# A change to a kernel

A Trainium2 kernel in raw Bass. Each change is traced through the code before it is run; then its result is given, and at the end why.

## The inputs

The reference program's inputs, by name, type and shape:

~~~text
x: float32 [3125, 256]
src: int32 [103125]
dst: int32 [103125]
edge_attr_20: float32 [103125, 20]
edge_weight: float32 [103125]
edge_weight_n2: float32 [103125]
L0_gnn_W: float32 [4, 256, 64]
L0_gnn_att_src: float32 [4, 64]
L0_gnn_att_dst: float32 [4, 64]
L0_gnn_bias: float32 [256]
L1_gnn_Wf1: float32 [20, 256]
L1_gnn_bf1: float32 [256]
L1_gnn_Wf2: float32 [256, 256]
L1_gnn_bf2: float32 [256]
L1_gnn_Wu1: float32 [256, 256]
L1_gnn_bu1: float32 [256]
L1_gnn_Wu2: float32 [256, 256]
L1_gnn_bu2: float32 [256]
L1_gnn_gamma: float32 [256]
L1_gnn_beta: float32 [256]
L2_gnn_gamma: float32 [256]
L2_gnn_beta: float32 [256]
L2_gnn_W_in: float32 [256, 256]
L2_gnn_b_in: float32 [256]
L2_gnn_W_out: float32 [256, 256]
L2_gnn_b_out: float32 [256]
L2_gnn_W_x2i: float32 [512, 512]
L2_gnn_b_x2i: float32 [512]
L2_gnn_W_h2h: float32 [256, 512]
L3_gnn_W_g1: float32 [256, 32]
L3_gnn_as_g1: float32 [32]
L3_gnn_ad_g1: float32 [32]
L3_gnn_b_g1: float32 [32]
L3_gnn_W_g2: float32 [32, 32]
L3_gnn_as_g2: float32 [32]
L3_gnn_ad_g2: float32 [32]
L3_gnn_b_g2: float32 [32]
L3_gnn_W_gf: float32 [32, 32]
L3_gnn_b_gf: float32 [32]
L3_gnn_W_m1: float32 [256, 64]
L3_gnn_b_m1: float32 [64]
L3_gnn_g_m1: float32 [64]
L3_gnn_be_m1: float32 [64]
L3_gnn_W_m2: float32 [64, 64]
L3_gnn_b_m2: float32 [64]
L3_gnn_g_m2: float32 [64]
L3_gnn_be_m2: float32 [64]
L3_gnn_W_m3: float32 [64, 32]
L3_gnn_b_m3: float32 [32]
L3_gnn_g_m3: float32 [32]
L3_gnn_be_m3: float32 [32]
L3_gnn_W_f: float32 [32, 256]
L3_gnn_b_f: float32 [256]
~~~

## The kernel

This version passes the check below. Parts that the changes do not touch are left out, as marked.

~~~python
from contextlib import ExitStack
import concourse.bass as bass
from concourse import mybir
F32 = mybir.dt.float32
BF16 = mybir.dt.bfloat16
F16 = mybir.dt.float16
I32 = mybir.dt.int32
ALU = mybir.AluOpType
ACT = mybir.ActivationFunctionType
AX = mybir.AxisListType.X
N = 3125
E = 103125
D = 256
P = 125
NT = N // P
LANES = 128
EC = 806
TAIL = E - (LANES - 1) * EC
EP, NQ = 816, 204
# ... lines 20 to 26 left out
assert EC - TAIL <= LANES
NB = NT * NT
CT_G = 12
# ... lines 30 to 34 left out
HEADS, FH = 4, 64
G3 = 32
HID, LAT = 64, 32
NSL = 5
NNI = NT // NSL
EPS = 1e-5
BIG = 1e30
SLOPE = 0.2
ROUND = 12582912.0
C_S, C_D, C_W, C_OW, C_REC = 0, 1, 2, 3, 4
QP = 12
S_IDX, S_LO, S_W, S_REC = D, D + 1, D + 2, D + 4
A_PART = (0, 0, 0, 1, 1, 2)
W_PART = (0, 1, 2, 0, 1, 0)
RK = len(A_PART) * (RB + 1)
NW = 5
# ... lines 51 to 57 stand in the diff
GE_C = TG * SLOTS
S2_G = -(-EC // TG)
S2_EARLY = 16 * SLOTS
assert S2_EARLY <= 4 * NT + 7 - SLOTS
S2_LATE = S2_G - 24 * SLOTS
def skewed(eng, turns, slots, stages, tail=0):
    deepest = max(lag for _, lag in stages)
    assert deepest < slots
# ... lines 66 to 87 left out
def gnn_kernel(nc, x, src, dst, edge_attr_20, edge_weight, edge_weight_n2, w, out):
    ctx = ExitStack()
    with ctx:
# ... lines 91 to 105 left out
        d_as = dram("src_scores", (HEADS * NT, P))
# ... lines 107 to 117 left out
        arena = sb("arena", [LANES, AR])
        def view(off, rows, n):
            assert off + n <= AR, (off, n)
            return arena[0:rows, off:off + n]
# ... lines 122 to 144 left out
        o_rec = o_e + 12 * EP
        pos_c = col(3).bitcast(I32).rearrange("p (j q) -> p j q", q=4)
        rec_c = view(o_rec, LANES, EC * C_REC).rearrange("p (e c) -> p e c", c=C_REC)
# ... lines 148 to 150 left out
        assert 1000 + NQ * 8 <= o_e - o_sd
        h1 = view(0, LANES, NT * HEADS * (FH + 1)).rearrange("p (i h f) -> p i h f", h=HEADS, f=FH + 1)
        o_b = NT * HEADS * (FH + 1)
        xs0 = view(o_b, P, NT * D).rearrange("p (i f) -> p i f", f=D)
        o_aux = o_b + NT * D
# ... lines 156 to 174 left out
        wf1 = view(o_wt + 3 * D + 4 * G3, RB + 1, 2 * D).rearrange("p (n f) -> p n f", n=2)
        assert o_wt + 5 * D + 4 * G3 <= o_e + 6 * EP, (o_wt, o_e)
        assert o_wt + 5 * D + 4 * G3 <= o_e + 3 * EP
# ... lines 178 to 188 stand in the diff
        o_tab = o_wt + 5 * D + 4 * G3
        assert o_stage + 3 * PAIRS * P <= o_tab
        tables = view(o_tab, 1, TAB).bitcast(I32)
# ... lines 192 to 200 left out
        assert o_diag <= o_e + 3 * EP
        tjunk = view(o_e + 4 * EP, LANES, NB)
        o_ohw = o_diag + HALF
        ohw = view(o_ohw, LANES, 4 * CT_G * P).rearrange("p (r j a k) -> p r j a k", r=2, j=CT_G, a=2)
# ... lines 205 to 215 stand in the diff
        o_x = o_c + AB
        xs = view(o_x, P, NT * D).rearrange("p (i f) -> p i f", f=D)
# ... lines 218 to 220 left out
        assert o_t + 9 * WD <= o_rec, (o_t + 9 * WD, o_rec)
# ... lines 222 to 224 left out
        r0T = view(0, LANES, 2 * N).rearrange("p (c n) -> p c n", c=2)
        r1T = view(o_r1, LANES, 2 * N).rearrange("p (c n) -> p c n", c=2)
# ... lines 227 to 236 left out
        assert T1 * C_REC + NB <= NT * D
        tables_w = view(o_oh + 2 * F_T * P, 1, TAB).bitcast(I32)
        assert o_oh + 2 * F_T * P + TAB <= o_x
# ... lines 240 to 275 left out
        oring = view(0, P, NSL * D).rearrange("p (s f) -> p s f", s=NSL)
# ... lines 277 to 280 left out
        idn = sb("idn", [LANES, LANES])
        idnb = sb("idnb", [LANES, LANES], BF16)
# ... lines 283 to 288 left out
        neg1, big1 = sb("neg1", [LANES, 1]), sb("big1", [LANES, 1])
# ... lines 290 to 306 left out
        mx = sb("mx", [P, NT, HEADS])
        amx = sb("amx", [P, NT, HEADS])
# ... lines 309 to 321 left out
        TOT = 60
# ... lines 323 to 334 left out
        assert o_w[0] <= 8 * D
# ... lines 336 to 340 left out
        bias0, bias_io, bg = sb("bias0", [P, D]), sb("bias_io", [P, 2 * D]), sb("bg", [P, 2, G3])
        cols = sb("cols", [LANES, 16])
# ... lines 343 to 348 stand in the diff
            return ps[2 + sl % 3]
        def third_at(sl):
# ... lines 351 to 357 left out
        W_RUN = (512 - LANES) // CT_G
        run_w = ps[7][:, LANES:512]
        IN_RUN = 512 // CT_G
        def weights_at(n):
            return 512 * (4 + n // IN_RUN) + CT_G * (n % IN_RUN)
        s = {n: sem(n) for n in """zeroed r_dve r_pe cleared consts in_edges in_ew in_x filled blank_c blank_s w_small w_more w_next  ln_stats link   go pool_go
             cnt_ready prefix_ready sorted_s att_ready parts_in
             r_built r_turn r_tcp r_cnt r_same r_relu r_red      r_end
             q_rec q_part q_sp q_dk q_mm q_mul q_red q_pos  ends_out ends_in tab_made tab_out tab_in
# ... lines 367 to 373 stand in the diff
             wb_oh wb_mm wb_free wb_ev
             table_ready a_mm a_cp""".split()}
        st_c = [sem(f"st_c{n}") for n in range(5)]
        st_w = [sem(f"st_w{n}") for n in range(3)]
        ctl = [sem(f"ct_ld{n}") for n in range(4)]
# ... lines 379 to 386 left out
        def nsem(name):
            if name[1:].isdigit():
                assert int(name[1:]) in NODE[name[0]], name
                return node[name[0]]
            if name not in slot_sem:
                slot_sem[name] = sem(name)
            return slot_sem[name]
        def nbase(name):
            return sum(NT * NODE_RATE.get(f"{name[0]}{k}", 1) for k in NODE[name[0]] if k < int(name[1:]))
        def nwait(eng, name, it, sl, back=0, c=0):
# ... lines 397 to 401 left out
            eng.wait_ge(nsem(name), nbase(name) + r * NSL * it + r * (sl - back) + (c or r))
        def all_tiles(eng, name):
            eng.wait_ge(nsem(name), nbase(name) + NT * NODE_RATE.get(name, 1))
# ... lines 405 to 410 left out
        def tiles(eng, *stages):
            skewed(eng, NNI, NSL, stages)
        def rows_of(i):
            return bass.ds(P * i, P)
        def flat(ap):
            return ap.rearrange("p a f -> p (a f)")
        def tile_no(it, sl):
            return NSL * it + sl
        def by_node(ap):
            return ap.rearrange("(i p) f -> p i f", p=P)
        def turn_wait(eng, semaphore, rate, slots, it, sl, back=0, c=0, base_=0):
# ... lines 422 to 426 left out
        Q_CUT = (0, 4, 24, 60, 96, 132, 168, NQ)
        Q_BATCH = len(Q_CUT) - 1
        FILTERS = EP // GE_C
        GROUPS = NB // PAIRS
        def by_pool(g):
            return g < S2_EARLY or g >= S2_LATE
        def ring_done(sl):
            return 16 * sum(by_pool(k) + min(TG, EC - TG * k) for k in range(sl, S2_G, SLOTS))
# ... lines 435 to 441 stand in the diff
        CT_USE = dict(maxima=(NT, 2), gat0=(NW * NT, 3), sums=(4 * NT, 3), gat1=(NW * NT, 4), gat2=(NW * NT, 4))
        def wait_counts(eng, stage_, q):
# ... lines 444 to 449 left out
            eng.wait_ge(ctl[r], 16 * (earlier + q // CT_USE[stage_][1] + 1))
# ... lines 451 to 462 left out
        def wload(to, frm):
            W_LOADS.append((to, frm))
        def wmore(to, frm):
            W_MORE.append((to, frm))
        def wlate(to, frm):
            W_LATE.append((to, frm))
# ... lines 469 to 509 left out
        def _(sp):
            def by_lane(to, frm, semaphore):
# ... lines 512 to 514 left out
                sp.dma_start(to[127:128, 0:TAIL], frm[(LANES - 1) * EC:E].unsqueeze(0)).then_inc(semaphore, 16)
# ... lines 516 to 523 left out
            for to, frm in W_LOADS:
                sp.dma_start(to, frm).then_inc(s["w_small"], 16)
# ... lines 526 to 534 left out
            for to, frm in W_MORE:
                sp.dma_start(to, frm).then_inc(s["w_more"], 16)
# ... lines 537 to 540 left out
            sp.dma_start(d_as, rows_t[:, 0, :]).then_inc(s["as_out"], 16)
            sp.wait_ge(s["cleared"], 3)
            sp.wait_ge(s["ends_in"], 16)
            sp.dma_start(ends_b, d_ends.rearrange("s d -> (s d)").partition_broadcast(LANES)).then_inc(s["ends_in"], 16)
# ... lines 545 to 570 left out
            for to, frm in W_LATE:
                sp.dma_start(to, frm).then_inc(s["w_next"], 16)
            sp.wait_ge(s["tab_out"], 32)
            sp.dma_start(tables, d_tab).then_inc(s["tab_in"], 16)
            sp.wait_ge(s["as_out"], 16)
            sp.wait_ge(s["scattered_c"], 16 * EC)
            for n in range(12):
# ... lines 578 to 584 stand in the diff
                sp.dma_start(ring_s[:, g % SLOTS, :, :], vf[:, TG * g:TG * (g + 1), :]).then_inc(fst[g % SLOTS], 16)
            def terms_out(n, rows):
                sp.wait_ge(s["ab_copied"], sum(1 if g["H"] == 1 else 2 for g in GAT[:n + 1]))
# ... lines 588 to 593 left out
            def terms_in(n, wn):
# ... lines 595 to 598 left out
                sp.dma_start(g["ab"][wn % 2], v.partition_broadcast(LANES)).then_inc(ab_in[wn % 2], 16)
            def attention_loads(n):
                g = GAT[n]
                for q in range(NW * NT):
# ... lines 603 to 610 left out
                    sp.dma_start(g["ct"][:, r, :], v_ct[:, b, WD * wn:WD * (wn + 1)]).then_inc(ctl[r], 16)
                    if n == 0 and wn == NW - 1 and b == 4:
                        sp.wait_ge(s["g_pre"], (NW - 1) * NT * HEADS)
                        for a, b_ in lanes_of(P):
# ... lines 615 to 621 stand in the diff
                sp.wait_ge(ringed[sl], ring_done(sl))
            all_tiles(sp, "a1")
            for a, b in lanes_of(P):
# ... lines 625 to 636 left out
            for n in range(12):
                cut = slice(n * (T1 // 12), (n + 1) * (T1 // 12))
                sp.dma_start(pay_w.rearrange("p c t -> p t c")[:, cut, :], vc[:, cut, :]).then_inc(s["cb_pay"], 16)
# ... lines 640 to 644 left out
            for r in range(3):
                sp.wait_ge(st_w[r], 16 * len(range(r, GROUPS, 3)))
# ... lines 647 to 653 left out
            for q in range(4 * NT):
# ... lines 655 to 659 left out
                sp.dma_start(a_ring[q % 3][:, 0:n], (v_in, v_out)[way][:, b, a0:a0 + n]).then_inc(ctl[q % 3], 16)
            for n in (1, 2):
                sp.wait_ge(s["as_copied"], n + 1)
                sp.dma_start(d_as[0:NT, :], rows_t[0:NT, 0, :]).then_inc(s["as_out"], 16)
                sp.wait_ge(s["as_out"], 16 * (n + 1))
                sp.dma_start(as3, d_as[0:NT, :].rearrange("i p -> (i p)").partition_broadcast(LANES))\
                  .then_inc(s["as_in"], 16)
# ... lines 667 to 670 left out
                        sp.dma_start(mask3[a:b, i % 4, :], masks[P * i + a:P * i + b, :]).then_inc(mask_in[i % 4], 16)
                terms_out(n, 2 * NT)
                attention_loads(n)
# ... lines 674 to 683 stand in the diff
            done = [0]
            def settle(ins):
                done[0] += 1
# ... lines 687 to 693 left out
            G.memset(idn[:, :], 0.0)
# ... lines 695 to 699 left out
            settle(G.affine_select(out=idn[:, :], in_=idn[:, :], compare_op=ALU.not_equal, fill=1.0,
# ... lines 701 to 771 left out
        def _(act):
            A = nc.scalar.activation
# ... lines 774 to 776 left out
            def turn_copies(g):
                act.wait_ge(s["r_turn"], 2 * g + 1)
                A(flat(sqt[:, 4 * g:4 * g + 4, :]), ps[0], ACT.Copy).then_inc(s["r_tcp"], 1)
# ... lines 780 to 782 left out
                A(flat(dqt[:, g % 3, :, :]), ps[1], ACT.Copy).then_inc(s["r_tcp"], 1)
                act.wait_ge(s["r_cnt"], g + 1)
                A(flat(bt[:, 1 + 4 * g:5 + 4 * g, :]), ps[2 + g % 2][:, 0:4 * NT], ACT.Copy).then_inc(s["r_tcp"], 1)
            def shared(g):
                for z in range(4 * g, 4 * g + 4):
# ... lines 788 to 790 left out
                    A(flat(same[:, z % 3, :, :]), ps[4 + z % 4], ACT.Relu, bias=neg1[:, :]).then_inc(s["r_relu"], 1)
# ... lines 792 to 796 left out
            for n in range(NQ // QP):
# ... lines 798 to 800 left out
                for q in range(4):
                    quarter = slice(32 * q, 32 * (q + 1))
                    A(spread[quarter, n % 2, :, q, :], parts[quarter, n % 2, :, :, :].rearrange("p j k d -> p j (k d)"),
                      ACT.Copy).then_inc(s["q_sp"], 1)
            def normalised(it, sl, to, rows=None):
                i = tile_no(it, sl)
                return A(to, flat((xs if rows is None else rows)[:, bass.ds(i, 1), :]), ACT.Relu,
                         bias=lnb[:, bass.ds(i, 1)], scale=lrstd[:, bass.ds(i, 1)])
            def to_ring(name, freed_by, rows=None):
                def stage_(it, sl):
                    nwait(act, freed_by, it, sl, back=NSL)
                    normalised(it, sl, hs[:, sl, :], rows).then_inc(nsem(name), 1)
                return stage_
            def norm_ready(name, ap):
                wait_once(act, "variance", name)
                A(ap, ap, ACT.Sqrt).then_inc(once["deviation"], 1)
                wait_once(act, "norm", name)
            def table0(it, sl):
# ... lines 819 to 822 left out
                A(flat(asd[0:P, i, :]), ps[3 + sl][0:P, D:TABW], ACT.Copy).then_inc(nsem("o0"), 1)
# ... lines 824 to 827 left out
            A(rows_t[:, 0, :], ps[0][0:HEADS * NT, 0:P], ACT.Copy).then_inc(s["as_copied"], 1)
            act.wait_ge(s["cleared"], 3)
            def attr_copy(it, sl):
                turn_wait(act, s["f_turned"], 1, SLOTS, it, sl)
                turn_wait(act, s["f_hidden"], 1, SLOTS, it, sl, back=2)
                A(rT[:, sl % 2, :], ps[4][0:RK, :], ACT.Copy).then_inc(s["f_tcopied"], 1)
            def silu(it, sl):
# ... lines 835 to 837 left out
                A(hidT[:, sl % 2, 1, :], ps[6], ACT.Silu).then_inc(s["f_act"], 1)
# ... lines 839 to 855 left out
            def begin_counts(m):
                two = [n for n in (2 * m, 2 * m + 1) if n < NB and n % (NT + 1) == 0]
                if not two:
                    A(ps[m % 4], zero1[:, :].to_broadcast([LANES, 512]), ACT.Copy).then_inc(s["cb_free"], 2)
                    return
                for n in (2 * m, 2 * m + 1):
                    frm = diag if n in two else zero1[:, :].to_broadcast([LANES, HALF])
                    last = A(ps[m % 4][:, HALF * (n % 2):HALF * (n % 2 + 1)], frm, ACT.Copy)
                last.then_inc(s["cb_free"], 2)
            def begin_weights(m):
                A(ps[m % 4], zero1[:, :].to_broadcast([LANES, 512]), ACT.Copy).then_inc(s["wb_free"], 2)
            def store_counts(g):
                blk, d0 = divmod(PAIRS * g, NT)
                cut, to = slice(PAIRS * (g % 3), PAIRS * (g % 3 + 1)), slice(P * d0, P * (d0 + PAIRS))
                for v, frm in ((v_ct, stage_c), (v_in, stage_in)):
                    act.dma_start(v[:, blk, to], frm[:, cut, :].rearrange("p b k -> p (b k)")).then_inc(st_c[g % 3], 16)
# ... lines 872 to 875 left out
            def sums_out(ends_, mm, taken, stored_on, each, begin, store, parts):
# ... lines 877 to 879 left out
                for m in range(twos):
# ... lines 881 to 884 left out
                    for n in range(a, z):
                        if n % PAIRS == 0 and n // PAIRS >= 3:
                            act.wait_ge(stored_on[n // PAIRS % 3], 16 * each * (n // PAIRS // 3))
# ... lines 888 to 890 left out
                    for u, v, b in [(a_, z_, 0)] if a_ < z_ else [(a_, a_ + 1, 0), (0, z_, 1)]:
                        for to, c, width in parts:
                            last = A(to[:, u:v, :], sums[:, b:b + v - u, c:c + width], ACT.Copy)
# ... lines 894 to 902 left out
                while stored < GROUPS:
                    store(stored)
                    stored += 1
# ... lines 906 to 932 stand in the diff
                act.wait_ge(s["as_out"], 16 * (n + 1))
                for k in range(2 if n == 0 else 1):
                    rows = HEADS * NT if n == 0 else 2 * NT
                    act.wait_ge(s["ab_turned"], n + 1)
                    A(rows_t[0:rows, k, :], ps[k][0:rows, 0:P], ACT.Copy).then_inc(s["ab_copied"], 1)
            def attention(n):
                g = GAT[n]
                H, F = g["H"], g["F"]
                mm0, out0 = g_steps[n], 2 * NW * sum(x_["H"] for x_ in GAT[:n])
                def scores(q):
                    wn, rest = divmod(q, NT * H)
                    b, h_ = divmod(rest, H)
                    act.wait_ge(s["g_pre"], mm0 + q + 1)
                    one = asd[:, b, h_:h_ + 1] if n == 0 else h3[:, b, G3 + 1:G3 + 2]
                    A(g["e1"][:, q % g["RE"], :], g["e1"][:, q % g["RE"], :], ACT.Exp, bias=one).then_inc(s["g_exp"], 1)
                def sums_out(q):
                    wn, rest = divmod(q, NT * H)
                    b, h_ = divmod(rest, H)
# ... lines 951 to 953 left out
                    for c, (a, z) in enumerate(WCUT):
                        to = g["outT"][0:F + 1, h_, :] if n == 0 else g["outT"][0:F + 1, :]
                        A(to[:, WD * wn + a:WD * wn + z], ps[gat_bank(n, wn, h_, c)][0:F + 1, 0:z - a], ACT.Copy)\
# ... lines 957 to 964 left out
            def h1_(it, sl):
                normalised(it, sl, flat(r1[:, bass.ds(tile_no(it, sl), 1), :])).then_inc(nsem("a1"), 1)
# ... lines 967 to 973 left out
            def agg(it, sl):
                nwait(act, "t2", it, sl, back=NSL)
                A(hs[:, sl, :], flat(r0[:, bass.ds(tile_no(it, sl), 1), :]), ACT.Copy).then_inc(nsem("a2"), 1)
            def silu_u(it, sl):
# ... lines 978 to 980 left out
                A(gu[:, sl, 1, :], second_at(sl)[:, P:2 * P], ACT.Silu, bias=cols[:, 1:2]).then_inc(nsem("b2"), 1)
            def bias_u(it, sl):
                nwait(act, "q2", it, sl)
                for c in range(2):
                    last = A(r1T[:, c, rows_of(tile_no(it, sl))], third_at(sl)[:, c * P:(c + 1) * P], ACT.Identity,
                             bias=cols[:, 2 + c:3 + c])
                last.then_inc(nsem("y2"), 1)
            act.wait_ge(s["e_add"], NG)
            tiles(act, (agg, 0), (silu_u, 2), (bias_u, 3))
            def affine(name, source, freed_by):
                def stage_(it, sl):
                    for f in freed_by:
                        nwait(act, f, it, sl, back=NSL)
                    for c in range(2):
                        last = A(tT[:, sl, c, :], source[:, c, rows_of(tile_no(it, sl))], ACT.Identity,
                                 bias=bsh[:, c:c + 1], scale=bsc[:, c:c + 1])
                    last.then_inc(nsem(name), 1)
# ... lines 998 to 1012 left out
            def gates(it, sl):
                nwait(act, "x4", it, sl)
                nwait(act, "d4", it, sl, back=1)
                for c in range(4):
                    last = A(gT[:, c, :], ps[3 + sl][:, c * P:(c + 1) * P], ACT.Sigmoid if c < 2 else ACT.Tanh,
                             bias=cols[:, 12 + c:13 + c])
                last.then_inc(nsem("g4"), 1)
            tiles(act, (gates, 0))
            def bias_stage(name, got, to, frm, bias):
                def stage_(it, sl):
                    nwait(act, got, it, sl)
                    A(to[:, rows_of(tile_no(it, sl))], frm(sl), ACT.Identity, bias=bias).then_inc(nsem(name), 1)
                return stage_
            def scores_copy(n):
                act.wait_ge(s["as_turned"], n + 1)
                act.wait_ge(s["ab_out"], (0, 32, 48)[n])
                A(rows_t[0:NT, 0, :], ps[0][0:NT, 0:P], ACT.Copy).then_inc(s["as_copied"], 1)
            def norm_relu(n, to, rows):
                norm_ready(f"bn{n}", bsc[0:rows, 0:1])
                A(to, to, ACT.Relu, bias=bsh[0:rows, 0:1], scale=bsc[0:rows, 0:1]).then_inc(once["relu"], 1)
# ... lines 1033 to 1041 left out
            def relu_out(name, freed_by):
                def stage_(it, sl):
                    nwait(act, freed_by, it, sl, back=NSL)
                    A(hs[:, sl, 0:G3], flat(acc3[:, bass.ds(tile_no(it, sl), 1), 0:G3]), ACT.Relu)\
                        .then_inc(nsem(name), 1)
# ... lines 1047 to 1055 left out
            def gf_bias(it, sl):
                nwait(act, "m9", it, sl)
                nwait(act, "f9", it, sl, back=NSL)
                A(tT[0:LAT, sl, 1, :], ps[3 + sl][0:LAT, 256:256 + P], ACT.Identity, bias=cols3[0:LAT, 9:10])\
                    .then_inc(nsem("b9"), 1)
            def out_relu(it, sl):
                nwait(act, "o9", it, sl)
                nwait(act, "y9", it, sl, back=NSL)
                A(hs[:, sl, :], ps[3 + sl][0:P, 0:D], ACT.Relu).then_inc(nsem("w9"), 1)
# ... lines 1065 to 1067 left out
        def _(pe):
# ... lines 1069 to 1123 left out
            for k in range(NQ // 2):
                n, j0 = divmod(2 * k, QP)
# ... lines 1126 to 1133 left out
            def turn(name, got, freed_by, rows=2 * LANES, banks=3):
                def stage_(it, sl):
# ... lines 1136 to 1143 left out
                    last.then_inc(nsem(name), 1)
                return stage_
            def table(name, got, freed_by, wide_w, width):
                def stage_(it, sl):
# ... lines 1148 to 1152 left out
                    last.then_inc(nsem(name), 1)
# ... lines 1154 to 1158 left out
            def scores_turn(n):
                pe.wait_ge(s["as_made"], n + 1)
                rows = HEADS * NT if n == 0 else NT
                frm = abc[:, 0:HEADS if n == 0 else 1, :].rearrange("p h i -> p (h i)")
                nc.tensor.transpose(ps[0][0:rows, 0:P], frm, idn[0:P, 0:P]).then_inc(s["as_turned"], 1)
# ... lines 1164 to 1198 left out
            def pair_counts(it, sl):
# ... lines 1200 to 1202 left out
                for k in range(CT_G // TG):
                    pe.sem_inc(s["go"], 1)
                    pe.wait_ge(s["cb_free"], (words[k] >> FREE_BIT) & (1024 - 1))
                    for j in range(TG):
                        MM(psall[:, bass.ds(half_at(words[k], j), 2 * P)], ohs[:, sl, TG * k + j, :],
                           ohw[:, sl, TG * k + j, :, :].rearrange("p a k -> p (a k)"),
                           start=False, stop=False, skip_group_check=True).then_inc(s["cb_mm"], 1)
            pe.wait_ge(s["tab_in"], 16)
# ... lines 1211 to 1225 stand in the diff
                for k in range(2 if n == 0 else 1):
                    heads = slice(HEADS * k, HEADS * (k + 1)) if n == 0 else slice(0, 2)
                    rows = HEADS * NT if n == 0 else 2 * NT
                    last = nc.tensor.transpose(ps[k][0:rows, 0:P], abc[:, heads, :].rearrange("p h i -> p (h i)"),
                                               idn[0:P, 0:P])
                last.then_inc(s["ab_turned"], 1)
            def attention(n):
                g = GAT[n]
                H, F = g["H"], g["F"]
                out0 = 2 * NW * sum(x_["H"] for x_ in GAT[:n])
                again = 1 if n == 0 else 4
                for q in range(STEPS[n]):
                    wn, rest = divmod(q, NT * H)
                    b, h_ = divmod(rest, H)
                    pe.wait_ge(s["g_mul"], g_steps[n] + q + 1)
                    for c, (a, z) in enumerate(WCUT):
                        if b == 0 and wn >= again:
                            pe.wait_ge(s["g_outT"], out0 + 2 * H * (wn - again) + 2 * h_ + c + 1)
                        rows = g["h"][:, b, h_, 0:F + 1] if n == 0 else g["h"][:, b, 0:F + 1]
                        last = MM(ps[gat_bank(n, wn, h_, c)][0:F + 1, 0:z - a], rows, g["e1"][:, q % g["RE"], a:z],
# ... lines 1246 to 1251 left out
            for i in range(NT):
                if i >= 8:
                    pe.wait_ge(s["g_fin"], i - 7)
                for h_ in range(HEADS):
                    last = nc.tensor.transpose(ps[i % 8][0:P, (FH + 1) * h_:(FH + 1) * (h_ + 1)],
                                               outT[:, h_, P * i:P * (i + 1)], idn[0:FH + 1, 0:FH + 1])
# ... lines 1258 to 1287 left out
            def mlp(name, got, freed_by, weight, source, to):
                def stage_(it, sl):
# ... lines 1290 to 1295 left out
                    last.then_inc(nsem(name), 1)
                return stage_
            def turn_back(name, got, freed_by, at):
                def stage_(it, sl):
# ... lines 1300 to 1304 left out
                    last.then_inc(nsem(name), 1)
# ... lines 1306 to 1327 left out
            def gates(it, sl):
# ... lines 1329 to 1338 left out
                last.then_inc(nsem("x4"), 1)
            pe.wait_ge(s["w_next"], 16 * (len(W_LATE) + 7))
            tiles(pe, (gates, 0), (turn_back("z4", "d4", ("y4", 1), lambda sl: ps[1]), 1))
            def first3(it, sl):
# ... lines 1343 to 1350 left out
                last.then_inc(nsem("m5"), 1)
            tiles(pe, (turn("t5", "a5", "c5", banks=2), 0), (first3, 1))
            def mlp3(name, freed_by, weight, source):
                def stage_(it, sl):
                    nwait(pe, freed_by, it, sl, back=NSL)
                    MM(ps[sl][:, 0:P], weight[:, :], source[:, rows_of(tile_no(it, sl))],
                       start=True, stop=True).then_inc(nsem(name), 1)
# ... lines 1358 to 1376 left out
            def table2(it, sl):
                nwait(pe, "c8", it, sl)
                nwait(pe, "o8", it, sl, back=NSL)
                MM(ps[3 + sl][0:P, 0:G3 + 3], tT[0:G3, sl, 0, :], wg2[:, :], start=True, stop=True)\
                    .then_inc(nsem("m8"), 1)
# ... lines 1382 to 1385 left out
            def latent(it, sl):
                nwait(pe, "c9", it, sl)
                nwait(pe, "w9", it, sl, back=NSL)
                MM(ps[3 + sl][:, 256:256 + P], wgf[:, :], tT[0:G3, sl, 0, :], start=True, stop=True)\
                    .then_inc(nsem("m9"), 1)
            def last3(it, sl):
                nwait(pe, "f9", it, sl)
                MM(ps[3 + sl][0:P, 0:D], onT[:, sl, :], wf[:, :], start=True, stop=True).then_inc(nsem("o9"), 1)
            tiles(pe, (turn("t9", "q9", "c9", G3), 0), (latent, 1), (last3, 2))
        @block.vector
        def _(dve):
            V = nc.vector
            links = [0]
            def link(ins):
                links[0] += 1
                ins.then_inc(s["link"], 1)
                dve.wait_ge(s["link"], links[0])
# ... lines 1403 to 1498 left out
            def sum_columns(n):
                cut = bt[:, 1 + TOT * n:1 + min(TOT * (n + 1), NQ), :]
                return V.tensor_reduce(tot_p[:, n, :], cut.rearrange("p j d -> p d j"), AX, ALU.add)
            def records(n):
                if n == 2:
                    dve.wait_ge(s["in_ew"], 16 * 6)
                at, frm = ((C_S, s_lo), (C_D, d_lo), (C_OW, ew2), (C_W, ew))[n]
# ... lines 1506 to 1575 left out
            def positions(b):
                cut = slice(Q_CUT[b], Q_CUT[b + 1])
# ... lines 1578 to 1592 left out
                V.tensor_copy(pos_c[:, cut, :], v).then_inc(s["q_pos"], 1)
# ... lines 1594 to 1658 left out
            def turn_copy(name, got, freed_by, rows=LANES, chunks=2, banks=3):
                def stage_(it, sl):
                    nwait(dve, got, it, sl)
                    nwait(dve, freed_by, it, sl, back=NSL)
                    V.tensor_copy(tT[0:rows, sl, 0:chunks, :], turned_at(sl, rows, banks)[:, 0:chunks, :])\
                        .then_inc(nsem(name), 1)
# ... lines 1665 to 1689 left out
            def attributes(it, sl):
# ... lines 1691 to 1697 left out
                V.tensor_tensor(rest, whole, part[:, :, 0, :], ALU.subtract).then_inc(s["f_step"], 1)
# ... lines 1699 to 1702 left out
                V.tensor_tensor(part[:, :, 5, :], rest, part[:, :, 3, :], ALU.subtract).then_inc(s["f_step"], 1)
# ... lines 1704 to 1725 left out
            V.tensor_copy(diag[:, 0:P], idn[:, 0:P]).then_inc(s["tab_made"], 1)
            link(V.tensor_copy(iota_p, iota[:, :]))
            def of_tiles(records, n, at, width):
                return records[:, n, bass.ds(at, CT_G)].unsqueeze(2).to_broadcast([LANES, CT_G, width])
            by_s = iota_p.unsqueeze(1).to_broadcast([LANES, CT_G, LANES])
            by_d = iota_p[:, 0:P].unsqueeze(1).to_broadcast([LANES, CT_G, P])
            for n in range(0, W_STEPS, IN_RUN):
                width = CT_G * min(IN_RUN, W_STEPS - n)
                last = V.tensor_copy(psall[:, weights_at(n):weights_at(n) + width],
                                     pay_c[:, C_W, CT_G * n:CT_G * n + width])
            link(last)
            def pair_onehots(n):
                it, sl = divmod(n, 2)
                turn_wait(dve, s["cb_mm"], CT_G, 2, it, sl, back=2, base_=1)
                at = CT_G * n
                V.tensor_tensor(ohd[:, sl, :, :], by_d, of_tiles(pay_c, C_D, at, P), ALU.is_equal)\
                    .then_inc(s["cb_oh"], 1)
                V.tensor_tensor(ohs[:, sl, :, :], by_s, of_tiles(pay_c, C_S, at, LANES), ALU.is_equal)\
                    .then_inc(s["cb_oh"], 1)
                turn_wait(dve, s["cb_oh"], 3, 2, it, sl, c=1)
                weights = psall[:, weights_at(n):weights_at(n) + CT_G]
                V.tensor_tensor(wdd[:, sl, :, :], ohd[:, sl, :, :], weights.unsqueeze(2).to_broadcast([LANES, CT_G, P]),
                                ALU.mult).then_inc(s["cb_oh"], 1)
            for n in range(W_STEPS):
# ... lines 1750 to 1762 stand in the diff
                link(V.scalar_tensor_tensor(m, m, SLOPE, m, ALU.mult, ALU.max))
                V.tensor_tensor(abc[:, 0:H, :].rearrange("p h i -> p i h"), ad, m, ALU.subtract)
                V.scalar_tensor_tensor(abc[:, H:2 * H, :].rearrange("p h i -> p i h"), ad, SLOPE, m,
                                       ALU.mult, ALU.subtract).then_inc(s["ab_made"], 1)
            def attention(n):
                g = GAT[n]
                H = g["H"]
                def scores(q):
                    wn, rest = divmod(q, NT * H)
                    b, h_ = divmod(rest, H)
# ... lines 1773 to 1776 left out
                    V.scalar_tensor_tensor(g["e1"][:, q % g["RE"], :], g["ab"][wn % 2][:, H + h_, :], as2[:, b, h_:h_ + 1],
                                           g["ab"][wn % 2][:, h_, :], ALU.add, ALU.max).then_inc(s["g_pre"], 1)
# ... lines 1779 to 1784 left out
                for q in range(STEPS[n] + 2):
                    if q < STEPS[n]:
                        scores(q)
                    if q >= 2 and q % g["AT_ONCE"] == g["AT_ONCE"] - 1 and g["AT_ONCE"] == 2:
# ... lines 1789 to 1795 stand in the diff
            link(V.tensor_tensor(xs, xs, bias0[:, :].unsqueeze(1).to_broadcast([P, NT, D]), ALU.add))
            def head_rows(i):
# ... lines 1798 to 1802 left out
            for i in range(NT):
# ... lines 1804 to 1806 left out
                for h_ in range(HEADS):
                    part = xs[:, i, h_ * FH:(h_ + 1) * FH]
                    last = V.scalar_tensor_tensor(part, head_rows(i)[:, h_, 0:FH], den[:, i, h_:h_ + 1], part,
# ... lines 1810 to 1846 left out
            def weighed(n):
                if n % W_RUN == 0:
                    width = CT_G * min(W_RUN, W_STEPS - n)
# ... lines 1850 to 1871 left out
            def node_stats(name, got, source, rows=LANES, chunks=2):
                def stage_(it, sl):
                    nwait(dve, got, it, sl)
                    i = tile_no(it, sl)
                    for c in range(chunks):
                        frm = source[:, c, rows_of(i)] if chunks == 2 else source[:, rows_of(i)]
                        last = V.bn_stats(flat(st[0:rows, c, bass.ds(i, 1), :]), frm)
                    last.then_inc(nsem(name), 1)
                return stage_
            def batchnorm(n, stats, gamma, beta, rows=LANES, chunks=2):
# ... lines 1882 to 1891 left out
                V.tensor_tensor(sh, beta, sh, ALU.subtract).then_inc(once["norm"], 1)
            tiles(dve, (turn_copy("c2", "t2", "p2", banks=2), 0), (node_stats("j2", "y2", r1T), 3))
            batchnorm(1, "j2", cols[:, 4:6], cols[:, 6:8])
            def x_add(name, got, at_):
                def stage_(it, sl):
                    nwait(dve, got, it, sl)
                    xt = flat(xs[:, bass.ds(tile_no(it, sl), 1), :])
                    V.tensor_tensor(xt, xt, at_(sl)[0:P, 0:D], ALU.add).then_inc(nsem(name), 1)
# ... lines 1900 to 1903 left out
            def feat_T(it, sl):
                nwait(dve, "t3", it, sl)
                V.tensor_copy(r0T[:, :, rows_of(tile_no(it, sl))], turned_at(sl)).then_inc(nsem("c3"), 1)
            tiles(dve, (feat_T, 0), (node_stats("j3", "c3", r0T), 1))
            batchnorm(2, "j3", cols[:, 8:10], cols[:, 10:12])
            def normed_back(it, sl):
                nwait(dve, "h3", it, sl)
                V.tensor_copy(r0T[:, :, rows_of(tile_no(it, sl))], tT[:, sl, :, :]).then_inc(nsem("v3"), 1)
            def feat_bias(it, sl):
                nwait(dve, "m3", it, sl)
                V.tensor_tensor(fio[:, :, bass.ds(tile_no(it, sl), 1), :].rearrange("p a i f -> p a (i f)"),
                                ps[3 + sl][0:P, :].rearrange("p (a f) -> p a f", a=2),
                                bias_io[:, :].rearrange("p (a f) -> p a f", a=2), ALU.add).then_inc(nsem("f3"), 1)
            tiles(dve, (normed_back, 0), (feat_bias, 1))
            def blend(it, sl):
# ... lines 1919 to 1921 left out
                h_ = r0T[:, :, rows_of(tile_no(it, sl))]
                for c, (a, b, op) in enumerate(((h_, ng, ALU.subtract), (o, ig, ALU.mult), (o, ng, ALU.add))):
                    if c:
                        nwait(dve, "d4", it, sl, c=c)
                    ins = V.tensor_tensor(o, a, b, op).then_inc(nsem("d4"), 1)
# ... lines 1927 to 1929 left out
            def table3(name, got, at_):
                def stage_(it, sl):
                    nwait(dve, got, it, sl)
                    V.tensor_copy(flat(h3[0:P, bass.ds(tile_no(it, sl), 1), :]), at_(sl)[0:P, 0:G3 + 3])\
                        .then_inc(nsem(name), 1)
# ... lines 1935 to 1941 left out
            def maxima3(n, blocks):
                dve.wait_ge(s["as_in"], 16 * (2 + n))
                for i in blocks:
# ... lines 1945 to 1947 left out
                    V.tensor_tensor_reduce(junk3, as3[0:P, :], mask3[:, i % 4, :], 1.0, -3e38,
                                           ALU.subtract, ALU.max, mx[:, i, 0:1]).then_inc(s["g_mx"], 1)
# ... lines 1950 to 1959 left out
            def last_attention(n):
# ... lines 1961 to 1963 left out
                for k, (a, b) in enumerate(((0, 13), (13, NT))):
# ... lines 1965 to 1979 left out
            def blend3(it, sl):
                nwait(dve, "b9", it, sl)
                nwait(dve, "o9", it, sl, back=NSL)
                V.tensor_scalar(tT[0:LAT, sl, 1, :], tT[0:LAT, sl, 1, :], 0.5, None, ALU.mult)\
                    .then_inc(nsem("f9"), 1)
                nwait(dve, "f9", it, sl, c=1)
                V.scalar_tensor_tensor(onT[0:LAT, sl, :], latT[:, rows_of(tile_no(it, sl))], 0.5,
                                       tT[0:LAT, sl, 1, :], ALU.mult, ALU.add).then_inc(nsem("f9"), 1)
# ... lines 1988 to 1994 stand in the diff
_FIRST = ["x", "src", "dst", "edge_attr_20", "edge_weight", "edge_weight_n2"]
_WEIGHTS = (["L0_gnn_" + n for n in ("W", "att_src", "att_dst", "bias")]
# ... lines 1997 to 2001 left out
def kernel(**inputs):
# ... lines 2003 to 2012 left out
    out = nc.dram_tensor("out_0", (N, D), F32, kind="ExternalOutput").ap()
# ... lines 2014 to 2016 left out
~~~

## The check

Each version is built for the chip and then run in the instruction-level simulator with its race detector on. The run must end, and the outputs must be finite and agree with the reference within bounds. A version can fail by a data race, a semaphore race, a deadlock, NaN or inf, wrong values, a read of memory that it has not written, or a refusal by the build. The simulator fills memory that was never written with NaN and refuses most reads of bytes that still belong to an earlier tile.

## Change 1, to the kernel above

~~~diff
--- before.py
+++ after.py
@@ -51,7 +51,9 @@
 WT = NT // NW
 WD = WT * P
 WC = (WD + 1) // 2
-BANKS_S = 7
+MAX_A, MAX_B, MASK_K = 16, 3, 8
+MASKS = -(-NT // MASK_K)
+EVEN = P + P % 2
 HALF = 256
 PAIRS = 5
 F_STEPS, W_STEPS, AHEAD = NG // F_G, T1 // CT_G, 3
@@ -178,11 +180,12 @@
         group_f, bsum = (view(o_rec + EC * C_REC + n * NG, 1, NG) for n in range(2))
         o_ring = o_rec
         ring_s = view(o_ring, LANES, SLOTS * TG * S_REC).rearrange("p (s j c) -> p s j c", s=SLOTS, j=TG)
-        as_b = view(o_b, LANES, HEADS * N).rearrange("p (h n) -> p h n", h=HEADS)
-        o_c = o_b + HEADS * N
+        as_b = view(o_b, LANES, HEADS * NT * EVEN).rearrange("p (h n) -> p h n", h=HEADS)
+        by_block = as_b.rearrange("p h (i k) -> p h i k", k=EVEN)
+        o_c, o_cb = o_b + HEADS * N, o_b + HEADS * NT * EVEN
         pay_c = view(o_b, LANES, T1 * C_REC).rearrange("p (t c) -> p c t", c=C_REC)
         assert T1 * C_REC <= 2 * N
-        o_oh_b = o_c
+        o_oh_b = o_cb
         ohs = view(o_oh_b, LANES, 2 * CT_G * LANES).rearrange("p (r j k) -> p r j k", r=2, j=CT_G)
         o_stage = o_oh_b + 2 * CT_G * LANES
         stage_c = view(o_stage, LANES, 3 * PAIRS * P).rearrange("p (b k) -> p b k", k=P)
@@ -205,11 +208,12 @@
         ohd, wdd = ohw[:, :, :, 0, :], ohw[:, :, :, 1, :]
         stage_in = view(o_ohw + 4 * CT_G * P, LANES, 3 * PAIRS * P).rearrange("p (b k) -> p b k", k=P)
         assert o_ohw + 4 * CT_G * P + 3 * PAIRS * P <= o_rec
-        ctd = view(o_c, LANES, 2 * N).rearrange("p (r s d) -> p r s d", r=2, s=NT)
-        o_m = o_c + 2 * N
-        maskb = view(o_m, P, N).bitcast(BF16).rearrange("p (r n) -> p r n", r=2)
-        mjunk = view(o_m + N, P, N)
-        assert o_m + 2 * N <= o_rec
+        ctd = view(o_cb, LANES, 2 * N).rearrange("p (r s d) -> p r s d", r=2, s=NT)
+        o_m = o_cb + 2 * N
+        mask_s = view(o_m, EVEN, NT * P + 1)[:, 0:NT * P].bitcast(BF16).rearrange("p (r s d) -> p r s d", r=2, s=NT)
+        maskb = view(o_m + N + 1, P, N).bitcast(BF16).rearrange("p (r n) -> p r n", r=2)
+        mjunk = view(o_m + 2 * N + 1, P, MAX_A * EVEN)
+        assert o_m + 2 * N + 1 + MAX_A * EVEN <= o_rec
         outT = view(o_b, FH + 1, HEADS * N).rearrange("p (h n) -> p h n", h=HEADS)
         AB = 2 * HEADS * WD
         ab = [view(o_c + n * AB, LANES, AB).rearrange("p (a d) -> p a d", a=2 * HEADS) for n in range(2)]
@@ -343,6 +347,8 @@
         cols3 = sb("cols3", [HID, 10])
         psall = ctx.enter_context(nc.psum_tensor("psall", [LANES, 8 * 512], F32))
         ps = [psall[:, 512 * n:512 * (n + 1)] for n in range(8)]
+        def half_words(n):
+            return ps[n].bitcast(BF16)
         def turned_at(sl, rows=LANES, banks=3):
             return ps[sl % banks][0:rows, 0:2 * P].rearrange("p (c n) -> p c n", c=2)
         def second_at(sl):
@@ -367,7 +373,7 @@
              scattered_c  as_made as_turned as_copied as_out as_in
                f_turned f_tcopied f_hidden f_act f_mm f_out f_aux f_step
              cb_pay cb_oh  cb_mm cb_free cb_ev as_more
-              x_tr x_mask x_max
+              x_neg x_tr x_cp x_mask x_max
              ab_made ab_turned ab_copied ab_out
              g_pre g_exp g_mul g_mm g_outT g_tr g_fin g_mx g_own0
              e_onehot e_msg e_sum e_add rows_out
@@ -435,7 +441,8 @@
         def ring_count(g):
             return sum(by_pool(k) + min(TG, EC - TG * k) for k in range(g % SLOTS, g + 1, SLOTS))
         def scores_of(h):
-            return d_as[h * NT:(h + 1) * NT, :].rearrange("i p -> (i p)").partition_broadcast(LANES)
+            return d_as[h * NT:(h + 1) * NT, :].partition_broadcast(LANES)
+        OUT0 = [32 * len(range(r, GROUPS, 3)) for r in range(3)] + [32 * len(range(r, NT, 2)) for r in range(2)]
         def masks_out(i):
             return 32 * (i // 2 + 1)
         ab_in = [sem(f"ab_in{n}") for n in range(2)]
@@ -578,7 +585,7 @@
                 cut = slice(n * (T1 // 12), (n + 1) * (T1 // 12))
                 sp.dma_start(pay_c.rearrange("p c t -> p t c")[:, cut, :], vc[:, cut, :]).then_inc(s["cb_pay"], 16)
             for h in (2, 3):
-                sp.dma_start(as_b[:, h, :], scores_of(h)).then_inc(s["as_in"], 16)
+                sp.dma_start(by_block[:, h, :, 0:P], scores_of(h)).then_inc(s["as_in"], 16)
             sp.wait_ge(s["sorted_s"], 1)
             for g in range(S2_EARLY, S2_LATE):
                 sp.wait_ge(ringed[g % SLOTS], 16 * ring_count(g - SLOTS))
@@ -615,7 +622,7 @@
                             sp.dma_start(xs[a:b_], by_node(x)[a:b_]).then_inc(s["in_x"], 16)
             for i in (NT - 2, NT - 1):
                 sp.wait_ge(st_c[3 + i % 2], masks_out(i))
-            sp.wait_ge(s["x_max"], HEADS * NT)
+            sp.wait_ge(s["x_max"], 2 * HEADS * NT)
             terms_out(0, 2 * HEADS * NT)
             attention_loads(0)
             for sl in range(SLOTS):
@@ -674,10 +681,10 @@
             def store(it, sl):
                 nwait(sp, "y9", it, sl)
                 sp.sem_inc(s["go"], 1)
-                sp.dma_start(out[rows_of(tile_no(it, sl)), :], oring[:, sl, :]).then_inc(nsem(f"k3_{sl}"), 16)
+                sp.dma_start(out[rows_of(tile_no(it, sl)), :], oring[:, sl, :]).then_inc(st_c[sl], 16)
             tiles(sp, (store, 0))
             for sl in range(NSL):
-                sp.wait_ge(nsem(f"k3_{sl}"), 16 * NNI)
+                sp.wait_ge(st_c[sl], OUT0[sl] + 16 * NNI)
         @block.gpsimd
         def _(pool):
             G = nc.gpsimd
@@ -906,27 +913,36 @@
             sums_out(ends_i, s["cb_mm"], s["cb_ev"], st_c, 2, begin_counts, store_counts,
                      ((stage_c, 0, P), (stage_in, P, P)))
             for h in (0, 1):
-                act.dma_start(as_b[:, h, :], scores_of(h)).then_inc(s["as_more"], 16)
+                act.dma_start(by_block[:, h, :, 0:P], scores_of(h)).then_inc(s["as_more"], 16)
             for r in range(3):
                 act.wait_ge(st_c[r], 32 * len(range(r, GROUPS, 3)))
             def count_load(i):
                 if i >= 2:
-                    act.wait_ge(s["x_tr"], BANKS_S * (i - 1))
+                    act.wait_ge(s["x_neg"], i - 1)
                 act.dma_start(ctd[:, i % 2, :, :], v_ct[:, :, P * i:P * (i + 1)]).then_inc(ctl[i % 2], 16)
+            def masked(i):
+                act.wait_ge(ctl[i % 2], 16 * (i // 2 + 1))
+                if i >= 2:
+                    act.wait_ge(s["x_cp"], MASKS * (i - 1))
+                A(mask_s[:, i % 2, :, :], ctd[0:EVEN, i % 2, :, :], ACT.Relu, bias=big1[0:EVEN, :], scale=-BIG)\
+                    .then_inc(s["x_neg"], 1)
             count_load(0)
+            count_load(1)
+            masked(0)
             for i in range(NT):
                 if i + 1 < NT:
-                    count_load(i + 1)
+                    masked(i + 1)
+                if i + 2 < NT:
+                    count_load(i + 2)
                 if i >= 2:
                     act.wait_ge(st_c[3 + i % 2], masks_out(i - 2))
-                    act.wait_ge(s["x_max"], HEADS * (i - 1))
-                for k in range(BANKS_S):
-                    width = min(4 * P, N - 4 * P * k)
-                    z = BANKS_S * i + k
-                    act.wait_ge(s["x_tr"], z + 1)
-                    A(maskb[:, i % 2, 4 * P * k:4 * P * k + width], ps[z % 8][0:P, 0:width], ACT.Relu,
-                      bias=big1[0:P, :], scale=-BIG).then_inc(s["x_mask"], 1)
-                act.wait_ge(s["x_mask"], BANKS_S * (i + 1))
+                for k in range(MASKS):
+                    z, cut = MASKS * i + k, slice(MASK_K * P * k, min(MASK_K * P * (k + 1), N))
+                    act.wait_ge(s["x_cp"], z + 1)
+                    n = (cut.stop - cut.start) // P
+                    frm = half_words(5 + z % 3)[0:P, 0:EVEN * n].rearrange("p (n k) -> p n k", k=EVEN)[:, :, 0:P]
+                    A(maskb[:, i % 2, cut].rearrange("p (n k) -> p n k", k=P), frm, ACT.Copy).then_inc(s["x_mask"], 1)
+                act.wait_ge(s["x_mask"], MASKS * (i + 1))
                 for a, b in lanes_of(P):
                     act.dma_start(masks[P * i + a:P * i + b, :], maskb[a:b, i % 2, :]).then_inc(st_c[3 + i % 2], 16)
             def terms_copy(n):
@@ -1211,15 +1227,27 @@
             write_banks(4, s["cb_mm"])
             skewed(pe, T1 // CT_G // 2, 2, [(pair_counts, 0)])
             for i in range(NT):
-                pe.wait_ge(ctl[i % 2], 16 * (i // 2 + 1))
-                for k in range(BANKS_S):
-                    z = BANKS_S * i + k
-                    if z >= 8:
-                        pe.wait_ge(s["x_mask"], z - 7)
-                    for j in range(4 * k, min(4 * k + 4, NT)):
-                        last = nc.tensor.transpose(ps[z % 8][0:P, P * (j % 4):P * (j % 4 + 1)], ctd[0:P, i % 2, j, :],
-                                                   idn[0:P, 0:P])
-                    last.then_inc(s["x_tr"], 1)
+                pe.wait_ge(s["x_neg"], i + 1)
+                def turned_mask(bank, at, j):
+                    return nc.tensor.transpose(half_words(bank)[0:P, EVEN * at:EVEN * (at + 1)], mask_s[:, i % 2, j, :],
+                                               idnb[0:EVEN, 0:EVEN])
+                if i:
+                    pe.wait_ge(s["x_max"], 2 * HEADS * (i - 1) + HEADS)
+                for j in range(MAX_A):
+                    last = turned_mask(j // MASK_K, j % MASK_K, j)
+                last.then_inc(s["x_tr"], 1)
+                if i:
+                    pe.wait_ge(s["x_max"], 2 * HEADS * i)
+                for j in range(MAX_A, NT):
+                    last = turned_mask(2 + (j - MAX_A) // MAX_B, (j - MAX_A) % MAX_B, j)
+                last.then_inc(s["x_tr"], 1)
+                for k in range(MASKS):
+                    z = MASKS * i + k
+                    if z >= 3:
+                        pe.wait_ge(s["x_mask"], z - 2)
+                    for j in range(MASK_K * k, min(MASK_K * (k + 1), NT)):
+                        last = turned_mask(5 + z % 3, j % MASK_K, j)
+                    last.then_inc(s["x_cp"], 1)
             def terms_turn(n):
                 pe.wait_ge(s["ab_made"], n + 1)
                 H = GAT[n]["H"]
@@ -1750,13 +1778,21 @@
                 pair_onehots(n)
             dve.wait_ge(s["as_in"], 32)
             dve.wait_ge(s["as_more"], 32)
+            halves = psall.bitcast(BF16)
+            parts_m = [(halves[0:P, 1024 * b0:1024 * b1].rearrange("p (b k) -> p b k", k=1024)[:, :, 0:EVEN * n],
+                        EVEN * n, j0, j1, to)
+                       for b0, b1, n, j0, j1, to in ((0, 2, MASK_K, 0, MAX_A, mx), (2, 5, MAX_B, MAX_A, NT, amx))]
+            link(V.memset(by_block[:, :, :, P:EVEN], 0.0))
             for i in range(NT):
-                dve.wait_ge(s["x_mask"], BANKS_S * (i + 1))
-                for h_ in range(HEADS):
-                    if i or h_:
-                        dve.wait_ge(s["x_max"], HEADS * i + h_)
-                    V.tensor_tensor_reduce(mjunk, as_b[0:P, h_, :], maskb[:, i % 2, :], 1.0, -3e38,
-                                           ALU.subtract, ALU.max, mx[:, i, h_:h_ + 1]).then_inc(s["x_max"], 1)
+                for n, (masked, each, j0, j1, to) in enumerate(parts_m):
+                    dve.wait_ge(s["x_tr"], 2 * i + n + 1)
+                    cut = slice(EVEN * j0, EVEN * j1)
+                    for h_ in range(HEADS):
+                        if i or n or h_:
+                            dve.wait_ge(s["x_max"], HEADS * (2 * i + n) + h_)
+                        V.tensor_tensor_reduce(mjunk[:, 0:EVEN * (j1 - j0)].rearrange("p (b k) -> p b k", k=each),
+                                               as_b[0:P, h_, cut].rearrange("p (b k) -> p b k", k=each),
+                                               masked, 1.0, -3e38, ALU.subtract, ALU.max, to[:, i, h_:h_ + 1]).then_inc(s["x_max"], 1)
             def bounds(H, ad):
                 m = amx[:, :, 0:H]
                 link(V.tensor_tensor(m, mx[:, :, 0:H], ad, ALU.add))
@@ -1789,7 +1825,8 @@
                         counted(q - 3)
                     if q >= 2 and g["AT_ONCE"] == 1:
                         counted(q - 2)
-            dve.wait_ge(s["x_max"], HEADS * NT)
+            dve.wait_ge(s["x_max"], 2 * HEADS * NT)
+            link(V.tensor_tensor(mx[:, :, :], mx[:, :, :], amx[:, :, :], ALU.max))
             bounds(HEADS, asd[0:P, :, HEADS:2 * HEADS])
             attention(0)
             dve.wait_ge(s["in_x"], 64)
@@ -1988,7 +2025,7 @@
             def x_out(it, sl):
                 nwait(dve, "w9", it, sl)
                 if not first(it):
-                    dve.wait_ge(nsem(f"k3_{sl}"), 16 * it)
+                    dve.wait_ge(st_c[sl], OUT0[sl] + 16 * it)
                 V.tensor_tensor(oring[:, sl, :], flat(xs[:, bass.ds(tile_no(it, sl), 1), :]), hs[:, sl, :], ALU.add)\
                     .then_inc(nsem("y9"), 1)
             tiles(dve, (turn_copy("c9", "t9", "m9", G3, 1), 0), (blend3, 2), (x_out, 3))
~~~

### Trace

**Step 1. Hunks in order.**
- Constants: `BANKS_S` goes; `MAX_A, MAX_B, MASK_K = 16, 3, 8`, `MASKS` = ceil(25/8) = 4, `EVEN` = 126.
- Views: `as_b` grows from 12500 to 4·25·126 = 12600 words; `by_block` is new; `o_cb` = `o_c` + 100 is the new base of `ohs`, `stage_c` and `ctd`.
- Views: `mask_s` is new, `maskb` moves, `mjunk` becomes 2016 words.
- `half_words(n)` gives bf16 views of PSUM banks.
- Semaphores `x_neg` and `x_cp` are added; the `k3_` ones are replaced by `st_c` plus `OUT0`.
- `scores_of` no longer flattens its slice; loads go to `by_block[:, h, :, 0:P]`.
- SP waits `x_max` at 200.
- ACT makes the mask before the turn (`masked`) and copies banks 5-7 to `maskb`.
- PE turns each mask block twice, into banks 0-4 and into banks 5-7.
- DVE reduces from PSUM in two parts into `mx` and `amx`, then joins them.

**Step 2. Space.** From `o_c`: `ctd` 100..6350, `mask_s` 6350..9475, `maskb` 9476..12601, `mjunk` 12601..14617. The changed assert bounds the end by `o_rec`. `o_x` = `o_c` + 5000, and `xs` ends at 11400. If `o_t` lies after `xs`, then `o_t + 9 * WD <= o_rec` puts `o_rec` at `o_c` + 17025 or more, which leaves room. The definition of `o_t` is left out, and so is that of `o_wt`, which governs `assert o_stage + 3 * PAIRS * P <= o_tab` after the shift by 100 words. These totals cannot be formed.

**Step 3. Does the larger `as_b` hit live bytes?** Heads 2 and 3 are loaded while `pay_c` is live. Head 2 starts at word 6300 and `T1 * C_REC <= 6250`, so they are apart. Head 3 ends at 12600, exactly where `ohs` now starts. Which feature buffers sit in `o_c`..`o_c`+100 at that moment is in left-out lines. `ab` still starts at `o_c` and overlaps the last 100 words of head 3. Its load follows `sp.wait_ge(s["x_max"], 2 * HEADS * NT)`, after every read of `as_b`.

**Step 4. Pad columns.** DMAs write columns 0..124 of each block. `link(V.memset(by_block[:, :, :, P:EVEN], 0.0))` writes column 125 after `as_in` 32 and `as_more` 32. The bytes are disjoint from the DMAs' bytes, and the link completes before the first reduction. The bytes of `pay_c` below are free: the `as_more` loads follow ACT's whole `sums_out`. Every word that DVE reads has a writer.

**Step 5. Row 125 of the masks.** `ctd[0:EVEN]` reads one partition more than before. `count_load` writes all 128 partitions, and `stage_c` comes from products with the 128-wide `ohs`. `diag` is `idn[:, 0:P]`, zero in row 125. With count 0, Relu(-BIG·0 + BIG) = BIG, so the pad contributes 0 - 1e30 and loses the maximum. With count 1 the fused affine gives exactly 0, and larger counts are clipped to 0. No NaN arises.

**Step 6. Is the transpose legal?** The input is `[126, 125]` bf16, the identity is `[126, 126]` bf16, and the output is `[125, 126]` bf16. The PSUM page of the Trainium skill says that 2-byte transposes write pairs as 4-byte words, right where runs are even and start on a 4-byte boundary. Each output starts at 252·at bytes and holds 126 elements, so both conditions hold. Eight blocks take 1008 of 1024 halves in a bank. Inputs start at multiples of 2 bytes, which is element alignment. Such a transpose always overwrites, so stale written-bits do no harm.

**Step 7. Shapes on DVE.** Part 0 reads banks 0-1 as `[125, 2, 1008]`; `as_b` words 0..2016 and `mjunk` split the same way. Part 1 reads banks 2-4 as `[125, 3, 378]`, and `as_b` words 2016..3150 give 1134 = 3·378. Block 24 goes to bank 2 + 8//3 = 4 at position 2. There is one PSUM tensor input, and the outputs lie in SBUF. `psall.bitcast(BF16)` is called on the tensor itself, while other bitcasts are on slices; whether the tensor object offers it is not shown.

**Step 8. PE against DVE.** At i=0 the turns wait for `x_neg` 1. ACT issued that Relu after the full `st_c` waits, so the count copies out of PSUM are finished. At i=1 banks 0-1 wait for `x_max` 4, which is part 0 of i=0, and banks 2-4 wait for 8. At i=12 the values are 92 and 96; at i=24 they are 188 and 192. DVE waits `x_tr` 1, 2 for i=0, 25, 26 for i=12 and 49, 50 for i=24, and PE increments exactly twice per i. No bank is written while it is read.

**Step 9. PE against ACT, banks 5-7.** For z=3 PE waits for `x_mask` 1, the copy of z=0 out of bank 5. For z=50 it waits for 48 and for z=99 for 97. ACT waits `x_cp` z+1. The last group has one block, so `n` = 1 and `cut` is 3000..3125. Before z=0, DVE's reads of the weights and of `iota_p` in banks 4-7 are behind `cb_oh`, PE's products and ACT's `sums_out`. These counts line up at every trip.

**Step 10. SBUF rings and progress on ACT.** `masked(2)` waits `x_cp` 4, meaning all turns of i=0; matmuls complete in program order, so the x_cp of the last one covers the earlier turns. ACT itself has waited `x_cp` 4 in trip 0, so nothing blocks. `count_load(2)` waits `x_neg` 1, and `count_load(24)` waits 23. Only ACT now reads `ctd`, so the old `x_tr` wait is not missed. The removed `x_max` wait guarded DVE's reads of `maskb`, which no longer exist. Stores still guard it by `st_c[3 + i % 2]`. The chain ACT → PE → DVE → PE has no cycle: DVE part 0 of i needs only the first turns, which need DVE's previous trip.

**Step 11. `mask_s` and `mjunk` over old data.** They can cover `ohw` and `stage_in`. Products reading `ohw` precede `sums_out`'s end; the stores of `stage_in` are closed by `act.wait_ge(st_c[r], 32 * len(...))`, and that passes on to DVE through `x_neg` and `x_tr`.

**Step 12. Joining the maxima.** After `x_max` 200 the linked maximum updates `mx`; `bounds` then overwrites `amx` as its scratch, reading only `mx`. No column is lost. SP's terms come after `st_c[3]` = 416 and `st_c[4]` = 384, so copies from banks 5-7 have finished before the attention loads.

**Step 13. Reused `st_c`.** `GROUPS` = 125 gives 42, 42, 41 uses of 32, and slots 3 and 4 give 13 and 12 uses. `OUT0` is [1344, 1344, 1312, 416, 384]. Every earlier increment was awaited by ACT or SP long before the output stage. `x_out` at trip `it` waits for `it` stores on its slot, and the final SP wait is `OUT0` + 80. Each old count is complete before a new increment.

**Step 14. Weighing.** No fault is found. The riskiest new access is DVE's direct read of banks 0-4 while PE refills them; `pe.wait_ge(s["x_max"], 2 * HEADS * (i - 1) + HEADS)` and its partner at `2 * HEADS * i` close it. The remaining doubt lies in unseen layout around `o_c` to `o_c`+100 and in `psall.bitcast`. The forecast is a pass.

Verdict before the run: it passes the check (chance of passing: 77 in 100).

### Result

The version passed the check. It also gave the right result on a Trainium2 chip.

## Why change 1 passed

A near version failed with a data race:

~~~text
RaceCondition: Single-core race (core 0)
WRITE(arena) without proper synchronization with prior op READ(arena) that updates st_c0 to 1360, but this WRITE only waited on st_c0 >= 1344. The prior op is SDMA packets on HWDGE queue of SP (qSPDynamicHW) engines 0,1,2,3,4 (#1514 on engine 0).
Prior Instruction I-1962 :  SP DMACopy out=[dt.float32@out_0_set:[[256, 125], [1, 256]]] in=[dt.float32@arena_set:[[40320, 125], [1, 256]]] queue=qSPDynamicHW mode=Copy oob_is_err=True cce_op=AluOpType.bypass single_packet=False ant_dge_precooked=True  update:S[st_c0]+=16
[cut]
~~~

From that version to this one:

~~~diff
--- before.py
+++ after.py
@@ -443,5 +443,5 @@
         def scores_of(h):
             return d_as[h * NT:(h + 1) * NT, :].partition_broadcast(LANES)
-        OUT0 = [16 * len(range(r, GROUPS, 3)) for r in range(3)] + [32 * len(range(r, NT, 2)) for r in range(2)]
+        OUT0 = [32 * len(range(r, GROUPS, 3)) for r in range(3)] + [32 * len(range(r, NT, 2)) for r in range(2)]
         def masks_out(i):
             return 32 * (i // 2 + 1)
~~~

The quiet risk is the reuse of `st_c` for the output stores. These semaphores keep their old totals, so every output wait must start above them. `store_counts` issues two DMAs per group, each adding 16. With `GROUPS` = 125, slots 0, 1 and 2 carry 42, 42 and 41 groups, or 1344, 1344 and 1312. `OUT0` uses 32 per group and gives exactly these. At trip 1, `dve.wait_ge(st_c[sl], OUT0[sl] + 16 * it)` on slot 0 asks for 1360, the value that the first output store reaches.

The near version used `16 * len(...)`, so `OUT0[0]` was 672 and the same wait asked for 688, long since met. The message says that the store's read of `arena` takes st_c0 to 1360, while the write had only waited for 1344. That 1344 is likely ACT's `act.wait_ge(st_c[r], 32 * len(range(r, GROUPS, 3)))`, reaching DVE through later semaphores. The write is likely DVE's into `oring` at trip 1; its instruction is cut from the message. The rule comes from the message: a write must be ordered after the completion of the earlier read of its bytes, here shown by the value 1360 of `st_c0`.

The DMA page agrees that only the full increment shows completion. In the new PSUM path, the two `x_max` waits on PE keep turns off banks that DVE still reads.

The trace in hindsight. The forecast was right. Step 13 decided the place that the near version breaks: it recomputed `OUT0` as [1344, 1344, 1312, 416, 384] and tied trip `it` to `it` stores. Steps 8 and 9 close the new PSUM accesses. The ranking in step 14 named the PSUM banks, whereas the near run shows the semaphore base to be an equally thin spot.

Steps 2 and 3 left layout open (`o_t`, `o_wt`, the 100 words after `o_c`), and step 7 left `psall.bitcast` open; the build and the passing run settle these for this version. Step 2's room estimate rested on a guess about `o_t`.

To carry over. When a change reuses a semaphore that earlier stages have raised only by DMAs, each adding 16, recount its old total as uses times DMAs per use times 16, and check that each new wait starts from exactly that base.
